# A change to a kernel

A Trainium2 kernel in raw Bass. Each change is traced through the code before it is run; then its result is given, and at the end why.

## The inputs

From the reference program:

~~~python
kernel_name = 'mk_cond_seq_d2_seqx_r2_1e7950'
~~~

The reference program's inputs, by name, type and shape:

~~~text
x: float32 [32, 128, 512]
cond_2048: float32 [32, 1024]
mask_BxS_ff1: float32 [32, 128]
mask_BxSx1_fk1: float32 [32, 128, 1]
L0_cond_norm_w: float32 [512]
L0_cond_norm_b: float32 [512]
L0_cond_q_w: float32 [512, 512]
L0_cond_q_b: float32 [512]
L0_cond_k_w: float32 [512, 512]
L0_cond_k_b: float32 [512]
L0_cond_v_w: float32 [512, 512]
L0_cond_v_b: float32 [512]
L0_cond_emb_w: float32 [1024, 1024]
L0_cond_emb_b: float32 [1024]
L0_cond_sb_norm_w: float32 [512]
L0_cond_sb_norm_b: float32 [512]
L0_cond_out_w: float32 [512, 512]
L0_cond_out_b: float32 [512]
L1_cond_ln_w: float32 [512]
L1_cond_ln_b: float32 [512]
L1_cond_Wq: float32 [512, 512]
L1_cond_bq: float32 [512]
L1_cond_Wk: float32 [512, 512]
L1_cond_bk: float32 [512]
L1_cond_Wv: float32 [512, 512]
L1_cond_bv: float32 [512]
L1_cond_W_emb: float32 [1024, 1024]
L1_cond_b_emb: float32 [1024]
L1_cond_ln2_w: float32 [512]
L1_cond_ln2_b: float32 [512]
L1_cond_W_out: float32 [512, 512]
L1_cond_b_out: float32 [512]
~~~

## The kernel

This version passes the check below. Parts that the changes do not touch are left out, as marked.

~~~python
from contextlib import ExitStack
import concourse.bass as bass
# ... lines 3 to 9 stand in the diff
P = 128
# ... lines 11 to 17 stand in the diff
    def __add__(self, n):
        return At(self.reg, self.const + n)
    def value(self):
        return self.const if self.reg is None else self.reg + self.const
class Stage:
    always = None
    def __init__(self, sem, first=0):
        self.sem, self.first = sem, first
def done(stage, at):
    if at.reg is None and at.const < stage.first:
        return stage.always
    return stage.sem, (at + (1 - stage.first)).value()
def landed(stage, group, slot):
    if group.reg is None and group.const < 0:
        return stage[slot].always
    return stage[slot].sem, group.value() * (16 // GROUP) + 16
def build(nc, t, out):
    B, T, D = t["x"].shape
    TE = t["cond_2048"].shape[1]
    C = D // P
    KE = TE // P
    N = GROUP * P
    G = B // GROUP
    assert T == P and B % (2 * GROUP) == 0 and 4 * B == P
# ... lines 42 to 51 left out
             mask=t["mask_BxSx1_fk1"].rearrange("b s o -> b (s o)")),
    ]
    H0, H1 = layers[0]["H"], layers[1]["H"]
# ... lines 55 to 61 stand in the diff
            return ctx.enter_context(nc.sbuf_tensor(name, shape, dt))
        def sem(name):
            return ctx.enter_context(nc.semaphore(name))
        def chunks(ap):
            return ap.rearrange("p (c n) -> p c n", c=C)
# ... lines 67 to 69 left out
        k_t = room[:, 0, :].rearrange("p (s n) -> p s n", s=2)
        prob_t = room[:, 3, :].rearrange("p (g n) -> p g n", g=HC0)
        place = [{j: j for j in range(4)}, {WK: WQ, WV: WK, WQ: WV, WO: WO}]
        hi = [{j: w_hi[:, p] for j, p in place[l].items()} for l in range(2)]
        lo = [{j: w_lo[:, p] for j, p in place[l].items()} for l in range(2)]
        col = sb("col", [P, 2, 6, C])
        NW, NBI, W2, B2, QB, KB = range(6)
        wide = sb("bias_wide", [P, 5, D])
# ... lines 78 to 87 stand in the diff
        ones_32nd = sb("ones_32nd", [P, P])
        norm_b_32 = sb("norm_b_32", [P, C, 32])
        pick = sb("pick", [P, 2 * B])
# ... lines 91 to 94 left out
        xt_hi = sb("xt_hi", [P, 2, C, N], F32R)
        xt_lo = sb("xt_lo", [P, 2, C, N], F32R)
        q_t = sb("q_t", [P, 2, C * N])
# ... lines 98 to 115 left out
        raw = [{j: [halves[1 + j][:, i] for i in range(2)] for j in (WQ, WK, WV)},
               {j: [halves[r][:, i] for i in range(2)] for j, r in ((WK, 1), (WV, 2), (WQ, 1), (WO, 3))}]
        raw[0][WO] = [q_t[:, 1, :].rearrange("p (c n) -> p c n", c=C // 2), v_s[:, 1]]
        cond_rows = v_s[0:B, 0].rearrange("p a b -> p (a b)")
        tanh_rows = z_s[0:B].rearrange("p a n -> p (a n)")
        silu_rows = yn[0:B].rearrange("p a n -> p (a n)")
        mask_rows = [z_a[0:B, l * P:(l + 1) * P] for l in range(2)]
        mask_tmp = [z_a[0:B, 2 * P:4 * P], th[0:B, 0:2 * P]]
# ... lines 124 to 129 left out
        bank = [ctx.enter_context(nc.psum_tensor(f"bank{i}", [P, D], F32)) for i in range(8)]
        FIRST = dict(X=(0, 1), PT=(4, 5), Q=(6, 7), K=(0, 1), V=(3, 4), PV=(7, 7), Y=(2, 2), H=(6, 7), O=(5, 6))
        SECOND = dict(X=(0, 1), K=(6, 7), V=(0, 6), Q=(2, 4), KT=(2, 4), QT=(3, 3), KV=(4, 4), Y=(5, 1), H=(3, 7), O=(5, 7))
        MIXED = FIRST | dict(K=(6, 7), V=(0, 1), Q=(3, 4))
        LAST_OUT = dict(O=(None, 1))
        k_exp = q_t
# ... lines 136 to 146 left out
        rec0 = sb("rec0", [P, 2, H0])
        once = sem("once")
# ... lines 149 to 156 stand in the diff
        eb1_in = sem("eb1_in")
        emb_in = [[sem(f"emb_in{l}_{k}") for k in range(KE // (1 + l))] for l in range(2)]
        emb_pe, emb_dve, film_pe, film_dve = (sem(n) for n in ("emb_pe", "emb_dve", "film_pe", "film_dve"))
        EMB_SUMS = (2, 4, 5)
        spread, bias_pe, bias_act, bias_sum_pe, bias_dve = (
            sem(n) for n in ("spread", "bias_pe", "bias_act", "bias_sum_pe", "bias_dve"))
        TURN = {(0, WQ): 1, (0, WK): 2, (0, WV): 3, (1, WK): 4, (1, WV): 5, (1, WQ): 6}
# ... lines 164 to 168 left out
        def stages(names, first=0):
            return {n: Stage(sem(n), first) for n in names.split()}
        s = stages("stats aggr rstd_a rstd_b neg_mean xn_full xn_turned xt_high xt_low "
                   "ka_pe kb_pe ka_out kb_out v_pe v_add v_mask mask_now qk_pe pv "
                   "y_norm stats2 aggr2 rstd2_a rstd2_b neg_mean2 yn_full h_pe z_a_full z_full tanh_full s_full "
                   "s_high s_low o_pe o_out res_full y_pe")
        s |= stages("pa_pe pb_pe pa_out pb_out masked0 masked1 masked2 masked3 neg0 neg1 neg2 neg3 "
                    "exp0 exp1 exp2 exp3 rec pt_pe0 pt_pe1 pt_pe2 pt_pe3 pt_out0 pt_out1 pt_out2 pt_out3 pv_out")
# ... lines 177 to 182 stand in the diff
            return At(None, i * GROUP) if 0 <= i < 2 * G else None
        def second(i):
            return None if pair(i) is None else pair(i) + 1
# ... lines 186 to 188 left out
        def loop(eng, step, first, last, recount=None):
# ... lines 190 to 199 left out
        LAST0 = At(None, B - 1)
        def sequence(dram, at):
            if at.reg is None:
                return dram[at.const]
            return dram[bass.ds(at.value(), 1)].rearrange("o t d -> (o t) d")
        def film_of(l, i, at):
            at = at + (-B * l)
            if at.reg is None:
                v = film_ab[:, l, i, :, at.const:at.const + 1]
            else:
                v = film_ab[:, l, i, :, bass.ds(at.value(), 1)]
            return v.broadcast_to([P, C, P])
        block = ctx.enter_context(nc.Block())
        @block.sync
        def _(sp):
            def load_col(l, i, name, signal):
                v = layers[l]["b"][name] if isinstance(name, int) else layers[l][name]
                sp.dma_start(col[:, l, i, :], v.rearrange("(c p) -> p c", p=P),
# ... lines 218 to 221 left out
            def load_wide(l, j, row):
                sp.dma_start(wide[:, row, :], layers[l]["b"][j].rearrange("(o n) -> o n", o=1).broadcast_to([P, D])
# ... lines 224 to 232 left out
            def load_emb_bias(l, signal):
                for h in range(2):
                    sp.dma_start(emb_bias[l][h * B:(h + 1) * B, :],
                                 layers[l]["eb"][h * D:(h + 1) * D].rearrange("(o n) -> o n", o=1).broadcast_to([B, D])
                                 ).then_inc(signal, 16)
            def load_front(l, n):
                for b in range(GROUP):
                    if l == 1 and n.reg is None:
                        sp.wait_ge(*landed(s["stored"], n + (-B), b))
                    sp.wait_ge(*done(s["xn_full"], n + (b - 2)))
# ... lines 243 to 253 stand in the diff
            def store(l, at, b):
                sp.wait_ge(*done(s["o_out"], at))
                sp.dma_start(sequence(dst[l], at + (-B * l)), x_out[:, b, :]).then_inc(s["stored"][b].sem, 16)
            def start():
# ... lines 258 to 260 left out
                for l in range(2):
                    sp.dma_start(mask_rows[l], layers[l]["mask"]).then_inc(mask_in, 16)
                load_weight(0, WK)
                sp.dma_start(cond_rows, t["cond_2048"]).then_inc(cond_in, 16)
                load_weight(0, WV)
                for i, name in ((QB, WQ), (KB, WK), (W2, "w2"), (B2, "b2")):
# ... lines 267 to 272 left out
                load_weight(0, WO)
                for j in (WQ, WK):
# ... lines 275 to 292 stand in the diff
                load_emb_bias(1, eb1_in)
            def step0(i, n, f, k, late, slot):
# ... lines 295 to 309 left out
                if i == 0:
                    sp.wait_ge(emb_pe, 2 * KE)
# ... lines 312 to 317 stand in the diff
            def step_mixed(i, n, f, k, late, slot):
                load_front(1, n)
# ... lines 320 to 325 stand in the diff
            def step1(i, n, f, k, late, slot):
                if n:
                    load_front(1, n)
                if k:
                    load_back(1, k, 0)
                if late:
# ... lines 332 to 337 stand in the diff
            loop(sp, step0, *LOOPS[0])
            steps(sp, step0, (G - 3, G - 2))
# ... lines 340 to 348 left out
        def _(pool):
            pool.memset(ident[:], 0.0).then_inc(once, 1)
            pool.wait_ge(once, 1)
            pool.affine_select(out=ident[:], in_=ident[:], compare_op=ALU.not_equal, fill=1.0, base=0,
# ... lines 353 to 367 stand in the diff
                pool.nop(nofuse=True)
                pool.tensor_scalar(v[:, 8:9], v[:, 7:8], EPS, None, ALU.add).then_inc(s[a_in].sem, 1)
# ... lines 370 to 376 left out
                pool.tensor_scalar(dst_ap, src_ap, v[:, 10:11], v[:, 9:10], ALU.add, ALU.mult
# ... lines 378 to 385 left out
            def v_mask(f, slot, b):
                at = f + b
                now = mask_col[:, at.const:at.const + 1] if at.reg is None else mask_col[:, bass.ds(at.value(), 1)]
# ... lines 389 to 395 left out
            def add_shift(l, k, b):
                pool.wait_ge(*done(s["z_a_full"], k + b))
                pool.wait_ge(*done(s["s_full"], k + (b - 2)))
                pool.tensor_tensor(chunks(z_s[:, b, :]), chunks(z_a[:]), film_of(l, 1, k + b), ALU.add
                                   ).then_inc(s["z_full"].sem, 1)
            def residual(l, k, b):
                pool.wait_ge(*landed(s["res_in"], k, b))
                pool.tensor_tensor(x_res[:, b, :], x_res[:, b, :], wide[:, OUT_BIAS[l], :], ALU.add
                                   ).then_inc(s["res_full"].sem, 1)
            def start():
# ... lines 406 to 409 left out
                pool.wait_ge(mask_ready, 1)
# ... lines 411 to 452 left out
            pool.wait_ge(consts, 1)
# ... lines 454 to 461 left out
        def _(act):
            act.wait_ge(consts, 1)
            def high_part(l, j, some=range(C)):
                act.wait_ge(w_in[l][j], 32)
                act.wait_ge(norm_in[l], 16 * 2)
                if l == 1:
                    act.wait_ge(*done(s[{WK: "pb_pe", WV: "kb_pe", WQ: "v_pe", WO: "o_pe"}[j]], LAST0))
                for c in some:
# ... lines 470 to 472 left out
                    else:
                        act.activation(hi[l][j][:, c], a, ACT.Identity, scale=col[:, l, NW, c:c + 1]
                                       ).then_inc(w_high[l][j], 1)
            def bias_part_out(l, j, b):
                n = TURN[l, j]
# ... lines 478 to 481 left out
            def xt_high(n, slot, b):
                act.wait_ge(*done(s["xn_turned"], n + b))
                act.activation(xt_hi[:, slot, :, b * P:(b + 1) * P], chunks(bank[FIRST["X"][b]][:]), ACT.Copy
                               ).then_inc(s["xt_high"].sem, 1)
            def q_out(f, slot, pair):
                act.wait_ge(*done(s["pa_pe" if pair == 0 else "pb_pe"], f))
                act.wait_ge(*done(s["qk_pe"], f + (-GROUP - 1)))
                from_bank = bank[FIRST["Q"][pair]][:].rearrange("p (c n) -> p c n", c=2)
                qv = chunks(q_t[:, slot, :])
                for j in range(2):
# ... lines 492 to 505 stand in the diff
                for g in some:
                    act.wait_ge(*done(s[f"neg{g}"], k + b))
                    for c in range(C):
                        i, h = C * g + c, HC0 * c + g
                        last = act.activation(prob[:, b, i, :], prob[:, b, i, :], ACT.Exp, bias=neg_max[:, b, i:i + 1],
                                              accum_out=row_sum[:, b, h:h + 1])
                    last.then_inc(s[f"exp{g}"].sem, 1)
            def prob_turned(k, b, some):
                act.wait_ge(*done(s["pv"], k + (b - 1)))
                for g in some:
                    act.wait_ge(*done(s[f"pt_pe{g}"], k + b))
                    act.activation(prob_t[:, g, :], bank[FIRST["PT"][g % 2]][:], ACT.Copy).then_inc(s[f"pt_out{g}"].sem, 1)
            def y_t_out(k, b):
                act.wait_ge(*done(s["pv"], k + b))
                act.wait_ge(*done(s["y_pe"], k + (b - 1)))
                act.activation(y_t[:], bank[FIRST["PV"][b]][:], ACT.Copy).then_inc(s["pv_out"].sem, 1)
# ... lines 522 to 530 left out
            def k_exps(f, slot, pair):
                act.wait_ge(*done(s[f"kmax{pair}"], f))
                act.wait_ge(*done(s["krec"], f + (-2 * GROUP)))
                v = k_exp[:, slot, pair * D:(pair + 1) * D].rearrange("p (g n) -> p g n", n=P)
                for i in range(2 * GROUP):
                    last = act.activation(v[:, i, :], v[:, i, :], ACT.Exp, bias=k_max[:, pair, i:i + 1],
# ... lines 537 to 542 left out
            def kt_out(k, b):
                act.wait_ge(*done(s["kt_pe"], k + b))
                act.wait_ge(*done(s["pv"], k + (b - GROUP)))
                act.activation(k_tok[b], bank[SECOND["KT"][b]][:], ACT.Copy).then_inc(s["kt_out"].sem, 1)
            def qt_out(k, b):
                act.wait_ge(*done(s["qk_pe"], k + b))
                act.wait_ge(*done(s["y_pe"], k + (b - GROUP)))
                act.activation(q_feat[b], bank[SECOND["QT"][b]][:], ACT.Copy).then_inc(s["qt_out"].sem, 1)
            def start():
# ... lines 552 to 556 left out
                high_part(0, WK)
                bias_part_out(0, WK, 3)
                high_part(0, WV)
                act.wait_ge(bias_dve, 1)
                q_out(f, 0, 0)
                q_out(f, 0, 1)
                bias_part_out(0, WV, 2)
                high_part(0, WO)
# ... lines 565 to 572 stand in the diff
                if late:
                    tanh(late + (-1), 1)
                exps(k, 0, (0,))
# ... lines 576 to 588 left out
                prob_turned(k, 0, (3,))
                exps(k, 1, (1,))
# ... lines 591 to 602 stand in the diff
                prob_turned(k, 1, (2, 3))
                if i == G - 2:
                    high_part(1, WK, (2, 3))
# ... lines 606 to 612 left out
            def step_mixed(i, n, f, k, late, slot):
                tanh(late + (-1), 1)
# ... lines 615 to 627 stand in the diff
                exps(k, 1, (1,))
                bias_part_out(1, WQ, 1)
# ... lines 630 to 645 left out
            def step1(i, n, f, k, late, slot):
                if k:
# ... lines 648 to 650 left out
                    qt_out(k, 0)
                    if i == G:
# ... lines 653 to 664 stand in the diff
                if k:
                    tanh(k, 0)
# ... lines 667 to 686 left out
        def _(dve):
            dve.wait_ge(consts, 1)
            def spread_norm_b(l):
                dve.wait_ge(norm_in[l], 16 * 2)
# ... lines 691 to 712 stand in the diff
                    last = dve.scalar_tensor_tensor(out=lo[l][j][:, c], in0=raw[l][j][c // 2][:, c % 2],
                                                    scalar=0.5 if j == WO else col[:, l, NW, c:c + 1],
                                                    in1=hi[l][j][:, c].bitcast(F32), op0=ALU.mult, op1=ALU.subtract)
                if C - 1 in some:
                    last.then_inc(w_split[l][j], 1)
            def bias_col(l, j, i, b):
                dve.wait_ge(par_in[l], PARS[l])
                dve.wait_ge(bias_sum_pe, TURN[l, j])
                dve.tensor_tensor(col[:, l, i, :], col[:, l, i, :], bank[b][:, 0:C], ALU.add).then_inc(bias_dve, 1)
            def bias_wide(l, j, row, b):
                dve.wait_ge(par_in[l], PARS[l])
                dve.wait_ge(bias_sum_pe, TURN[l, j])
                dve.tensor_tensor(wide[:, row, :], wide[:, row, :], bank[b][:], ALU.add).then_inc(bias_dve, 1)
            def embed_sum(l, part, b):
                done_pe = (KE, KE + 4, 2 * KE)[l + part]
                dve.wait_ge(emb_pe, done_pe)
                if part == 1:
                    dve.wait_ge(emb_dve, EMB_SUMS[1])
                    dve.tensor_tensor(emb_sum[1], bank[b][:], emb_sum[1], ALU.add).then_inc(emb_dve, 1)
# ... lines 732 to 736 left out
                dve.tensor_tensor(emb_sum[l][0:2 * B], bank[b][0:2 * B, :], emb_bias[l][0:2 * B, :], ALU.add
                                  ).then_inc(emb_dve, 1)
                dve.tensor_copy(emb_sum[l][2 * B:4 * B], bank[b][2 * B:4 * B, :]).then_inc(emb_dve, 1)
            def film(l, b):
                per_col = lambda i: col[:, l, i, :].rearrange("p (c o) -> p c o", o=1).broadcast_to([P, C, B])
                scale, shift = (bank[b][:, i * C * B:(i + 1) * C * B].rearrange("p (c b) -> p c b", b=B) for i in range(2))
                dve.wait_ge(film_pe, l + 1)
                dve.wait_ge(par_in[l], PARS[l])
                for i, p in enumerate((W2, B2)):
                    dve.scalar_tensor_tensor(out=film_ab[:, l, i], in0=scale, scalar=1.0, in1=per_col(p),
                                             op0=ALU.add, op1=ALU.mult).then_inc(film_dve, 1)
                dve.wait_ge(film_dve, 3 * l + 2)
                dve.tensor_tensor(film_ab[:, l, 1], film_ab[:, l, 1], shift, ALU.add).then_inc(film_dve, 1)
# ... lines 750 to 759 left out
            def xt_low(n, slot, b):
                dve.wait_ge(*done(s["xt_high"], n + b))
                hs = xt_hi[:, slot, :, b * P:(b + 1) * P]
                dve.tensor_tensor(xt_lo[:, slot, :, b * P:(b + 1) * P], chunks(bank[FIRST["X"][b]][:]), hs.bitcast(F32),
                                  ALU.subtract).then_inc(s["xt_low"].sem, 1)
            def softmax(k, b, some):
                if 0 in some:
                    dve.wait_ge(*landed(s["mask_row_in"], k, b))
                row = mask_row[:, b, :].rearrange("p (o n) -> p o n", o=1).broadcast_to([P, HC0, P])
                for c in some:
                    heads = slice(HC0 * c, HC0 * (c + 1))
                    dve.wait_ge(*done(s["qk_pe"], k + b))
                    dve.wait_ge(*done(s[f"pt_pe{c}"], k + (b - 2)))
                    dve.tensor_tensor(prob[:, b, heads, :], bank[c][:].rearrange("p (r n) -> p r n", r=HC0), row,
                                      ALU.add).then_inc(s[f"masked{c}"].sem, 1)
# ... lines 775 to 781 left out
            def v_add(l, bk, f, slot, b):
                dve.wait_ge(*done(s["v_pe"], f + b))
                dve.wait_ge(*done(s["pv"], f + (b - 2 * GROUP)))
                dve.tensor_tensor(v_s[:, slot, b, :], bank[bk["V"][b]][:], wide[:, VALUE_BIAS[l], :], ALU.add
                                  ).then_inc(s["v_add"].sem, 1)
            def y_norm(l, k, kslot, b):
# ... lines 788 to 790 left out
                if l == 0:
                    dve.wait_ge(*done(s["rec"], k + b))
                    yb, h, rc = bank[FIRST["Y"][b]], H0, rec0[:, b, :]
                else:
                    dve.wait_ge(*done(s["qrec"], k + b))
                    yb, h, rc = bank[SECOND["Y"][b]], H1, q_rec[:, kslot, b, :]
                hv = lambda ap: ap.rearrange("p (h e) -> p h e", h=h)
                dve.tensor_tensor(hv(y_s[:]), hv(yb[:]),
                                  rc.rearrange("p (h o) -> p h o", o=1).broadcast_to([P, h, D // h]),
# ... lines 800 to 802 left out
            def film_scale(l, k, b):
                dve.wait_ge(*done(s["h_pe"], k + b))
                dve.wait_ge(*done(s["z_full"], k + (b - 1)))
                dve.tensor_tensor(chunks(z_a[:]), chunks(bank[(FIRST, SECOND)[l]["H"][b]][:]), film_of(l, 0, k + b),
                                  ALU.mult).then_inc(s["z_a_full"].sem, 1)
            def silu(k, b):
# ... lines 809 to 811 left out
                dve.scalar_tensor_tensor(out=s_s[:], in0=th[:], scalar=1.0, in1=z_s[:, b, :],
                                         op0=ALU.add, op1=ALU.mult).then_inc(s["s_full"].sem, 1)
            def s_low_part(k, b):
                dve.wait_ge(*done(s["s_high"], k + b))
                dve.wait_ge(*done(s["o_pe"], k + (b - 2)))
                dve.tensor_tensor(s_lo[:, b, :], s_s[:], s_hi[:, b, :].bitcast(F32), ALU.subtract
                                  ).then_inc(s["s_low"].sem, 1)
            def output(bk, at, b):
                dve.wait_ge(*done(s["o_pe"], at + b))
                dve.wait_ge(*done(s["res_full"], at + b))
# ... lines 822 to 828 stand in the diff
            def k_inverse(f, slot):
                for pair in range(2):
# ... lines 831 to 834 left out
            def q_add(bk, f, b):
                dve.wait_ge(*done(s["q_pe"], f + b))
                dve.wait_ge(*done(s["qsub"], f + (b - 1)))
                dve.tensor_tensor(q_tmp[:], bank[bk["Q"][b]][:], wide[:, QUERY_BIAS, :], ALU.add).then_inc(s["q_add"].sem, 1)
            def q_soft(f, slot, b):
# ... lines 840 to 843 left out
                dve.wait_ge(*done(s["qk_pe"], f + (b - 2 * GROUP)))
                dve.wait_ge(*done(s["qsum"], f + (b - 2 * GROUP)))
                dve.tensor_tensor(q_exp[:, slot, b, :].rearrange("p (h e) -> p h e", h=H1), qv,
                                  q_max[:].rearrange("p (h o) -> p h o", o=1).broadcast_to([P, H1, DH1]),
                                  ALU.subtract).then_inc(s["qsub"].sem, 1)
            def q_sums(f, slot, b):
                dve.wait_ge(*done(s["qexp"], f + b))
                dve.wait_ge(*done(s["qrec"], f + (b - 1)))
                dve.tensor_reduce(q_sum[:], q_exp[:, slot, b, :].rearrange("p (h e) -> p h e", h=H1), AX.X, ALU.add
# ... lines 853 to 856 left out
            def kv_out(k, kslot, b):
# ... lines 858 to 860 left out
                for h in range(2):
                    q2 = slice(DH1 * h, DH1 * (h + 1))
                    rc = k_rec[q2, kslot].rearrange("p a (j g) -> p (a j) g", g=GROUP)[:, :, b:b + 1]
                    last = dve.tensor_tensor(chunks(kv_blocks[b])[q2, :, q2], chunks(bank[SECOND["KV"][b]][:])[q2, :, q2],
                                             rc.broadcast_to([DH1, C, DH1]), ALU.mult)
                last.then_inc(s["att_out"].sem, 1)
            def start():
# ... lines 868 to 872 left out
                dve.wait_ge(mask_pe, 1)
                dve.tensor_copy(mask_col[:], bank[4][:, 0:2 * B]).then_inc(mask_ready, 1)
                low_part(0, WQ)
                cut_mask(0)
                low_part(0, WK)
                bias_col(0, WQ, QB, 5)
                low_part(0, WV)
                bias_col(0, WK, KB, 5)
# ... lines 881 to 885 left out
                dve.scalar_tensor_tensor(out=silu_rows, in0=tanh_rows, scalar=1.0, in1=cond_rows,
                                         op0=ALU.add, op1=ALU.mult).then_inc(cond_dve, 1)
                bias_wide(0, WV, VALUE_BIAS[0], 5)
                dve.wait_ge(bias_dve, TURN[0, WV])
                v_add(0, FIRST, pair(0), 0, 0)
                dve.wait_ge(cond_pe, 1)
                dve.tensor_scalar(silu_cond.rearrange("p k b -> p (k b)"), bank[2][:, 0:KE * B], 0.5, None, ALU.mult
                                  ).then_inc(cond_dve, 1)
                v_add(0, FIRST, pair(0), 0, 1)
# ... lines 895 to 897 left out
            def step0(i, n, f, k, late, slot):
# ... lines 899 to 913 left out
                if late:
                    output(FIRST, late + (-1), 1)
# ... lines 916 to 922 left out
                v_add(0, FIRST, f, slot, 0)
                if i == 0:
# ... lines 925 to 931 stand in the diff
                    low_part(1, WK, (0, 1))
                silu(k, 0)
# ... lines 934 to 939 left out
                v_add(0, FIRST, f, slot, 1)
                if i == G - 2:
                    low_part(1, WK, (2, 3))
                    low_part(1, WV)
                output(FIRST, k, 0)
                if i == 0:
                    film(1, 6)
            def step_mixed(i, n, f, k, late, slot):
                film_scale(0, late + (-1), 1)
                softmax(k, 0, (0, 1))
                silu(late + (-1), 1)
                softmax(k, 0, (2,))
                s_low_part(late + (-1), 1)
                softmax(k, 0, (3,))
                stats1(n, 0)
# ... lines 955 to 960 stand in the diff
                sums_inverse(k, 0)
                y_norm(0, k, 1 - slot, 0)
                sums_inverse(k, 1)
                dve.wait_ge(bias_dve, TURN[1, WV])
# ... lines 965 to 974 left out
                dve.wait_ge(bias_dve, TURN[1, WQ])
                q_add(MIXED, f, 0)
                q_soft(f, slot, 0)
                output(FIRST, k, 0)
# ... lines 979 to 981 left out
            def step1(i, n, f, k, late, slot):
# ... lines 983 to 989 left out
                elif late:
                    output(SECOND, late + (-1), 1)
# ... lines 992 to 997 left out
                if f:
                    k_soft(f, slot, 0)
# ... lines 1000 to 1002 left out
                if f:
                    k_soft(f, slot, 1)
                if n:
                    stats1(n, 1)
                if f:
                    v_add(1, SECOND, f, slot, 0)
# ... lines 1009 to 1013 left out
                if f:
                    q_add(SECOND, f, 0)
# ... lines 1016 to 1050 left out
        def _(pe):
            pe.wait_ge(consts, 1)
# ... lines 1053 to 1057 left out
            def recount(reg, shift):
                for b, those in before.items():
                    before[b] = tuple((sm, At(reg, at.const + shift)) for sm, at in those)
            def times(signal, n):
                return Stage(signal), At(None, n - 1)
            def need(l, j):
                pe.wait_ge(w_split[l][j], 1)
            def bias_part(l, j, b):
                claim(b, times(bias_act, TURN[l, j]))
# ... lines 1067 to 1072 left out
            def bias_sum(l, j, b, as_column):
                n = TURN[l, j]
                claim(b, times(bias_dve, n))
# ... lines 1076 to 1084 left out
            def embed(l, some, b, sums):
                claim(b, times(emb_dve, sums))
                pe.wait_ge(cond_dve, 2)
                for k in some:
                    ring = len(emb_in[l])
                    pe.wait_ge(emb_in[l][k % ring], 16 * (k // ring + 1))
                    for h in range(2):
                        q = (2 * (k % 2) + h) * B
                        last = pe.matmul(bank[b][q:q + B, :], silu_cond[:, k, :], emb_w[l][k][:, h * D:(h + 1) * D],
                                         start=(k - some[0] < 2), stop=(some[-1] - k < 2), tile_position=(0, q))
                    last.then_inc(emb_pe, 1)
            def film(l, b):
                claim(b, times(film_dve, 3 * (l + 1)))
                pe.wait_ge(emb_dve, EMB_SUMS[2 * l])
                for k in range(2 * C):
                    last = pe.matmul(bank[b][:, k * B:(k + 1) * B], emb_sum[l][:, (k % C) * P:(k % C + 1) * P],
                                     pick[:, (k // C) * B:(k // C + 1) * B], start=True, stop=True)
                last.then_inc(film_pe, 1)
            def turn(n, b):
                claim(FIRST["X"][b], (s["xt_low"], n + b))
                pe.wait_ge(*done(s["xn_full"], n + b))
                for c in range(C):
                    last = pe.transpose(bank[FIRST["X"][b]][:, c * P:(c + 1) * P], xn[:, b, c * P:(c + 1) * P], ident[:])
# ... lines 1108 to 1112 left out
            def project(l, f, slot, w, pair, to, sm, reader):
                claim(to, (s[reader], f))
                pe.wait_ge(*done(s["xt_low"], f + (GROUP - 1)))
# ... lines 1116 to 1129 stand in the diff
                for kc in range(C):
                    last = three(bank[to][:], xt_hi[:, slot, kc, b * P:(b + 1) * P], xt_lo[:, slot, kc, b * P:(b + 1) * P],
                                 hi[l][w][:, kc, :], lo[l][w][:, kc, :], kc == 0, kc == C - 1)
                last.then_inc(s[sm].sem, 1)
            def queries0(f, slot, pair):
                project(0, f, slot, WQ, pair, FIRST["Q"][pair], ("pa_pe", "pb_pe")[pair], ("pa_out", "pb_out")[pair])
            def keys(l, f, slot, pair):
                project(l, f, slot, WK, pair, (FIRST, SECOND)[l]["K"][pair], ("ka_pe", "kb_pe")[pair],
                        ("ka_out", "kb_out")[pair])
# ... lines 1139 to 1142 left out
            def scores(k, kslot, b):
                qv = chunks(q_t[:, kslot, :])
                kv = chunks(k_t[:, kslot, :])
                if b == 0:
                    for n in ("pa_out", "pb_out", "ka_out", "kb_out"):
# ... lines 1148 to 1150 left out
                for c in range(C):
                    for g in range(HC0):
                        rows = slice(DH0 * g, DH0 * (g + 1))
                        last = pe.matmul(bank[g][:, c * P:(c + 1) * P], qv[rows, c, b * P:(b + 1) * P],
                                         kv[rows, c, b * P:(b + 1) * P], start=True, stop=True,
                                         tile_position=(DH0 * g, 0))
                last.then_inc(s["qk_pe"].sem, 1)
            def turn_probs(k, b, some):
                for g in some:
                    to = FIRST["PT"][g % 2]
                    pe.wait_ge(*done(s[f"exp{g}"], k + b))
                    claim(to, (s[f"pt_out{g}"], k + b))
                    for c in range(C):
                        last = pe.transpose(bank[to][:, c * P:(c + 1) * P], prob[:, b, C * g + c, :], ident[:])
                    last.then_inc(s[f"pt_pe{g}"].sem, 1)
            def weigh(k, kslot, b):
                to = FIRST["PV"][b]
# ... lines 1168 to 1178 left out
            def y_rows(k, b):
                to = FIRST["Y"][b]
                claim(to, (s["y_norm"], k + b))
                pe.wait_ge(*done(s["pv_out"], k + b))
                for c in range(C):
                    last = pe.transpose(bank[to][:, c * P:(c + 1) * P], y_t[:, c * P:(c + 1) * P], ident[:])
# ... lines 1185 to 1200 left out
            def turn_k(k, kslot, b):
# ... lines 1202 to 1205 left out
                kv = k_exp[:, kslot, :].rearrange("p (c g n) -> p c g n", c=C, g=GROUP)
# ... lines 1207 to 1209 left out
            def turn_q(k, kslot, b):
# ... lines 1211 to 1215 left out
                last.then_inc(s["qk_pe"].sem, 1)
# ... lines 1217 to 1237 left out
            def start():
# ... lines 1239 to 1242 left out
                pe.wait_ge(mask_in, 32)
                for l in range(2):
                    last = pe.transpose(bank[4][:, l * B:(l + 1) * B], mask_rows[l], ident[0:B, 0:B])
                last.then_inc(mask_pe, 1)
# ... lines 1247 to 1258 left out
                values(0, FIRST, f, 0, 0)
# ... lines 1260 to 1262 left out
                for k in range(KE):
                    last = pe.transpose(bank[2][:, k * B:(k + 1) * B], silu_rows[:, k * P:(k + 1) * P], ident[0:B, 0:B])
                last.then_inc(cond_pe, 1)
                values(0, FIRST, f, 0, 1)
# ... lines 1267 to 1269 left out
            def step0(i, n, f, k, late, slot):
# ... lines 1271 to 1277 left out
                if late:
                    output(0, FIRST, late + (-1), 1)
# ... lines 1280 to 1283 left out
                if i == G - 3:
                    bias_part(1, WK, 6)
# ... lines 1286 to 1291 left out
                values(0, FIRST, f, slot, 0)
                if i == 0:
                    embed(1, range(4, KE), 6, EMB_SUMS[2])
                if i == G - 3:
                    bias_sum(1, WK, 6, True)
# ... lines 1297 to 1304 left out
                values(0, FIRST, f, slot, 1)
                if i == 0:
                    need(0, WO)
                output(0, FIRST, k, 0)
# ... lines 1309 to 1311 left out
                    film(1, 6)
                    claim(6, *kept)
# ... lines 1314 to 1320 stand in the diff
                scores(k, 1 - slot, 1)
                output(0, FIRST, late + (-1), 1)
# ... lines 1323 to 1339 left out
                output(0, FIRST, k, 0)
                turn_yn(0, k, 1)
                queries1(MIXED, f, slot, 1)
            def step1(i, n, f, k, late, slot):
# ... lines 1344 to 1347 left out
                if late and i != G:
                    output(1, SECOND, late + (-1), 1)
# ... lines 1350 to 1361 left out
                if f:
                    values(1, SECOND, f, slot, 0)
                if k:
                    query(k, 1)
                if f:
                    queries1(SECOND, f, slot, 0)
                if k:
                    turn_yn(1, k, 0)
                if f:
                    values(1, SECOND, f, slot, 1)
                if k:
                    turn_yn(1, k, 1)
                if f:
                    queries1(SECOND, f, slot, 1)
# ... lines 1376 to 1399 left out
    for name, value in inputs.items():
# ... lines 1401 to 1407 left out
~~~

## The check

Each version is built for the chip and then run in the instruction-level simulator with its race detector on. The run must end, and the outputs must be finite and agree with the reference within bounds. A version can fail by a data race, a semaphore race, a deadlock, NaN or inf, wrong values, a read of memory that it has not written, or a refusal by the build. The simulator fills memory that was never written with NaN and refuses most reads of bytes that still belong to an earlier tile. The race detector takes semaphore waits and drains, with what follows from them, as order. Queue order serves between TensorE's matmuls and transposes, except in the row-tile case below; on another engine it does not order a compute instruction's write after an earlier compute instruction's read, whatever the distance. It also counts as data races, when nothing orders them, two engines on one PSUM bank and 32-partition quadrant, reads included; two matmuls from different row tiles of one tiling mode into one bank and quadrant; and two Pool instructions in which different Q7 cores both read or both write the same 16 partitions, the cores being counted from each operand's start partition. A wait on an engine's compute instruction covers its earlier compute instructions. Most reads of SBUF or PSUM bytes last written under another tensor's name are refused, padding included.

## Change 1, to the kernel above

~~~diff
--- before.py
+++ after.py
@@ -3,7 +3,6 @@
 from concourse import mybir
 F32 = mybir.dt.float32
 F32R = mybir.dt.float32r
-BF16 = mybir.dt.bfloat16
 ALU = mybir.AluOpType
 ACT = mybir.ActivationFunctionType
 AX = mybir.AxisListType
@@ -11,7 +10,6 @@
 GROUP = 2
 EPS = 1e-5
 MASKED = -1000000.0
-PART_ROWS = (0, 32, 64)
 class At:
     def __init__(self, reg, const):
         self.reg, self.const = reg, const
@@ -55,7 +53,7 @@
     DH0, DH1 = D // H0, D // H1
     HC0 = P // DH0
     WQ, WK, WV, WO = range(4)
-    mask_bias = nc.dram_tensor("mask_bias", [B, P], F32, kind="Internal").ap()
+    mask_bias = [nc.dram_tensor(f"mask_bias{l}", [B, P], F32, kind="Internal").ap() for l in range(2)]
     middle = nc.dram_tensor("between_layers", [B, T, D], F32, kind="Internal").ap()
     with ExitStack() as ctx:
         def sb(name, shape, dt=F32):
@@ -78,10 +76,8 @@
         VALUE_BIAS, OUT_BIAS, QUERY_BIAS = (0, 3), (1, 4), 2
         film_ab = sb("film_ab", [P, 2, 2, C, B])
         silu_cond = film_ab[:, 1].rearrange("p i c b -> p (i c b)").rearrange("p (k b) -> p k b", k=KE)
-        mask_parts = sb("mask_parts", [B, 3, P], BF16)
         mask_row = sb("mask_row", [P, GROUP, P])
-        mask_wide = sb("mask_wide", [P, B * P], BF16)
-        ones_parts = sb("ones_parts", [P, P], BF16)
+        mask_pair = sb("mask_pair", [P, N])
         mask_col = sb("mask_col", [P, 2 * B])
         mask_now = sb("mask_now", [P, 1])
         ident = sb("ident", [P, P])
@@ -149,8 +145,8 @@
         consts = sem("consts")
         Stage.always = (consts, 1)
         cond_in, cond_act, cond_pe, cond_dve = (sem(f"cond_{n}") for n in ("in", "act", "pe", "dve"))
-        mask_in, mask_cut, mask_saved, mask_moved, mask_pe, mask_ready = (
-            sem(f"mask_{n}") for n in ("in", "cut", "saved", "moved", "pe", "ready"))
+        mask_in, mask_cut, mask_saved, mask_pe, mask_ready = (
+            sem(f"mask_{n}") for n in ("in", "cut", "saved", "pe", "ready"))
         norm_in = [sem(f"norm_in{l}") for l in range(2)]
         par_in = [sem(f"par_in{l}") for l in range(2)]
         PARS = (16 * 8, 16 * 6)
@@ -177,6 +173,7 @@
         s |= stages("kt_pe kt_out qt_out att_out kmax0 kmax1 kexp0 kexp1 krec q_pe q_add qmax qsub qexp qsum qrec", B)
         for n in ("x_in_full", "res_in", "stored", "mask_row_in"):
             s[n] = [Stage(sem(f"{n}{b}")) for b in range(GROUP)]
+        s["mask_pair_in"] = Stage(sem("mask_pair_in"), B)
         src = [t["x"], middle]
         dst = [middle, out]
         def pair(i):
@@ -243,11 +240,18 @@
                     sp.wait_ge(*done(s["stats"], n + (b - 2)))
                     sp.dma_start(x_in[:, b, :], sequence(src[l], n + (b - B * l))).then_inc(s["x_in_full"][b].sem, 16)
             def load_mask(f, b):
-                sp.wait_ge(mask_saved, 16)
+                sp.wait_ge(mask_saved, 32)
                 sp.wait_ge(*done(s["masked3"], f + (b - 2)))
                 at = f + b
-                row = mask_bias[at.const:at.const + 1, :] if at.reg is None else mask_bias[bass.ds(at.value(), 1), :]
+                row = mask_bias[0][at.const:at.const + 1, :] if at.reg is None else mask_bias[0][bass.ds(at.value(), 1), :]
                 sp.dma_start(mask_row[:, b, :], row.broadcast_to([P, P])).then_inc(s["mask_row_in"][b].sem, 16)
+            def load_mask_pair(f):
+                sp.wait_ge(*done(s["kb_out"], f + (-GROUP)))
+                at = f + (-B)
+                flat = mask_bias[1].rearrange("(o b) p -> o (b p)", o=1)
+                row = (flat[:, at.const * P:at.const * P + N] if at.reg is None
+                       else flat[:, bass.ds(at.value() * P, N)])
+                sp.dma_start(mask_pair[:], row.broadcast_to([P, N])).then_inc(s["mask_pair_in"].sem, 16)
             def load_back(l, k, b):
                 sp.wait_ge(*landed(s["stored"], k + (-GROUP), b))
                 sp.dma_start(x_res[:, b, :], sequence(src[l], k + (b - B * l))).then_inc(s["res_in"][b].sem, 16)
@@ -275,18 +279,15 @@
                     sp.wait_ge(bias_pe, TURN[0, j])
                     sp.wait_ge(w_split[0][j], 1)
                     load_emb(0, (4 + 2 * j, 5 + 2 * j))
-                sp.wait_ge(mask_cut, 2)
-                sp.dma_start(mask_bias, mask_tmp[0][:, P:2 * P]).then_inc(mask_saved, 16)
+                sp.wait_ge(mask_cut, 4)
+                for l in range(2):
+                    sp.dma_start(mask_bias[l], mask_tmp[l][:, P:2 * P]).then_inc(mask_saved, 16)
                 load_norm(1)
                 for i, name in ((W2, "w2"), (B2, "b2"), (KB, WK)):
                     load_col(1, i, name, par_in[1])
                 load_wide(1, WQ, QUERY_BIAS)
                 load_wide(1, WV, VALUE_BIAS[1])
                 load_wide(1, WO, OUT_BIAS[1])
-                sp.wait_ge(mask_cut, 8)
-                for j, row in enumerate(PART_ROWS):
-                    sp.dma_start(mask_wide[row:row + 1, :].rearrange("o (b n) -> o b n", b=B),
-                                 mask_parts[:, j, :]).then_inc(mask_moved, 16)
                 for b in range(GROUP):
                     load_mask(pair(0), b)
                 sp.wait_ge(bias_sum_pe, 3)
@@ -312,6 +313,7 @@
                     load_weight(1, WK)
                     load_weight(1, WV)
                 if i == G - 2:
+                    load_mask_pair(n)
                     sp.wait_ge(bias_pe, TURN[1, WK])
                     sp.wait_ge(w_split[1][WK], 1)
                     load_weight(1, WQ)
@@ -320,6 +322,7 @@
                 load_back(0, k, 0)
                 store(0, late, 1)
                 load_back(0, k, 1)
+                load_mask_pair(n)
                 sp.wait_ge(*done(s["pv"], LAST0))
                 load_weight(1, WO)
                 store(0, k, 0)
@@ -332,6 +335,9 @@
                     store(0 if i == G else 1, late, 1)
                 if k:
                     load_back(1, k, 1)
+                if n:
+                    load_mask_pair(n)
+                if k:
                     store(1, k, 0)
             start()
             steps(sp, step0, (0,))
@@ -353,15 +359,8 @@
                                pattern=[[-1, P]], channel_multiplier=1).then_inc(once, 1)
             pool.memset(minus_half[:], -0.5).then_inc(once, 1)
             pool.memset(ones_32nd[:], 1.0 / 32).then_inc(once, 1)
-            pool.memset(ones_parts[:], 0.0).then_inc(once, 1)
-            pool.wait_ge(once, 5)
-            for r0 in PART_ROWS:
-                last = pool.memset(ones_parts[r0:r0 + 1, :], 1.0)
-            last.then_inc(once, 1)
-            pool.wait_ge(once, 6)
-            pool.tensor_tensor(pick[:], ident[:, 0:2 * B], ident[:, 2 * B:4 * B], ALU.add).then_inc(once, 1)
-            pool.wait_ge(once, 7)
-            pool.memset(mask_wide[:], 0.0).then_inc(consts, 1)
+            pool.wait_ge(once, 4)
+            pool.tensor_tensor(pick[:], ident[:, 0:2 * B], ident[:, 2 * B:4 * B], ALU.add).then_inc(consts, 1)
             def rsqrt_norm(b, which, mv, a_in, rs, nm, full, src_ap, dst_ap, at, dst_free):
                 v = stat[:, which, b, :]
                 pool.wait_ge(*done(s[mv], at))
@@ -492,14 +491,14 @@
                     c = 2 * pair + j
                     last = act.activation(qv[:, c, :], from_bank[:, j, :], ACT.Identity, bias=col[:, 0, QB, c:c + 1])
                 last.then_inc(s["pa_out" if pair == 0 else "pb_out"].sem, GROUP)
-            def k_out(l, f, slot, pair):
+            def k_out(f, slot, pair):
                 act.wait_ge(*done(s["ka_pe" if pair == 0 else "kb_pe"], f))
                 act.wait_ge(*done(s["qk_pe"], f + (-GROUP - 1)))
-                from_bank = bank[(FIRST, SECOND)[l]["K"][pair]][:].rearrange("p (c n) -> p c n", c=2)
-                kv = chunks((k_t, k_exp)[l][:, slot, :])
+                from_bank = bank[FIRST["K"][pair]][:].rearrange("p (c n) -> p c n", c=2)
+                kv = chunks(k_t[:, slot, :])
                 for j in range(2):
                     c = 2 * pair + j
-                    last = act.activation(kv[:, c, :], from_bank[:, j, :], ACT.Identity, bias=col[:, l, KB, c:c + 1])
+                    last = act.activation(kv[:, c, :], from_bank[:, j, :], ACT.Identity, bias=col[:, 0, KB, c:c + 1])
                 last.then_inc(s["ka_out" if pair == 0 else "kb_out"].sem, GROUP)
             def exps(k, b, some):
                 act.wait_ge(*done(s["rec"], k + (b - 2)))
@@ -565,8 +564,8 @@
                 act.wait_ge(cond_in, 16)
                 act.activation(tanh_rows, cond_rows, ACT.Tanh, scale=0.5).then_inc(cond_act, 1)
                 act.wait_ge(bias_dve, 2)
-                k_out(0, f, 0, 0)
-                k_out(0, f, 0, 1)
+                k_out(f, 0, 0)
+                k_out(f, 0, 1)
                 for b in range(GROUP):
                     xt_high(pair(1), 1, b)
             def step0(i, n, f, k, late, slot):
@@ -591,12 +590,12 @@
                 if i == G - 3:
                     bias_part_out(1, WK, 6)
                 y_t_out(k, 0)
-                k_out(0, f, slot, 0)
+                k_out(f, slot, 0)
                 prob_turned(k, 1, (0,))
                 exps(k, 1, (2,))
                 prob_turned(k, 1, (1,))
                 exps(k, 1, (3,))
-                k_out(0, f, slot, 1)
+                k_out(f, slot, 1)
                 if i == G - 2:
                     bias_part_out(1, WV, 6)
                     high_part(1, WK, (0, 1))
@@ -615,13 +614,10 @@
                 exps(k, 0, (0,))
                 s_high(late + (-1), 1)
                 exps(k, 0, (1,))
-                act.wait_ge(bias_dve, TURN[1, WK])
-                k_out(1, f, slot, 0)
                 prob_turned(k, 0, (0,))
                 exps(k, 0, (2,))
                 prob_turned(k, 0, (1,))
                 exps(k, 0, (3,))
-                k_out(1, f, slot, 1)
                 prob_turned(k, 0, (2,))
                 exps(k, 1, (0,))
                 prob_turned(k, 0, (3,))
@@ -653,12 +649,10 @@
                         s_high(late + (-1), 1)
                     kt_out(k, 1)
                 if f:
-                    k_out(1, f, slot, 0)
                     k_exps(f, slot, 0)
                 if k:
                     qt_out(k, 1)
                 if f:
-                    k_out(1, f, slot, 1)
                     k_exps(f, slot, 1)
                 if i == G:
                     high_part(1, WO)
@@ -691,22 +685,11 @@
                 dve.tensor_copy(norm_b_32[:], col[:, l, NBI, :].rearrange("p (c o) -> p c o", o=1).broadcast_to([P, C, 32])
                                 ).then_inc(spread, 1)
             def cut_mask(l):
-                n = (0, 2)[l]
                 a, b = (mask_tmp[l][:, i * P:(i + 1) * P] for i in range(2))
                 dve.wait_ge(mask_in, 32)
                 dve.tensor_scalar(a, mask_rows[l], -1.0, 1.0, ALU.mult, ALU.add).then_inc(mask_cut, 1)
-                dve.wait_ge(mask_cut, n + 1)
+                dve.wait_ge(mask_cut, 2 * l + 1)
                 dve.tensor_scalar(b, a, MASKED, None, ALU.mult).then_inc(mask_cut, 1)
-                if l == 0:
-                    return
-                dve.wait_ge(mask_cut, n + 2)
-                dve.tensor_copy(mask_parts[:, 0, :], b).then_inc(mask_cut, 1)
-                dve.wait_ge(mask_cut, n + 3)
-                dve.tensor_tensor(a, b, mask_parts[:, 0, :], ALU.subtract).then_inc(mask_cut, 1)
-                dve.wait_ge(mask_cut, n + 4)
-                dve.tensor_copy(mask_parts[:, 1, :], a).then_inc(mask_cut, 1)
-                dve.wait_ge(mask_cut, n + 5)
-                dve.tensor_tensor(mask_parts[:, 2, :], a, mask_parts[:, 1, :], ALU.subtract).then_inc(mask_cut, 1)
             def low_part(l, j, some=range(C)):
                 for c in some:
                     dve.wait_ge(w_high[l][j], c + 1)
@@ -822,7 +805,19 @@
                 dve.tensor_tensor(x_out[:, b, :], bank[bk["O"][b]][:], x_res[:, b, :], ALU.add
                                   ).then_inc(s["o_out"].sem, 1)
             def k_soft(f, slot, pair):
-                dve.wait_ge(*done(s["ka_out" if pair == 0 else "kb_out"], f))
+                if pair == 0:
+                    dve.wait_ge(s["mask_pair_in"].sem, (f + (-B)).value() * (16 // GROUP) + 16)
+                out = s["ka_out" if pair == 0 else "kb_out"]
+                dve.wait_ge(*done(s["ka_pe" if pair == 0 else "kb_pe"], f))
+                dve.wait_ge(*done(s["qk_pe"], f + (-GROUP - 1)))
+                from_bank = bank[SECOND["K"][pair]][:].rearrange("p (c n) -> p c n", c=2)
+                kv = chunks(k_exp[:, slot, :])
+                for j in range(2):
+                    c = 2 * pair + j
+                    last = dve.scalar_tensor_tensor(out=kv[:, c, :], in0=from_bank[:, j, :], scalar=col[:, 1, KB, c:c + 1],
+                                                    in1=mask_pair[:], op0=ALU.add, op1=ALU.add)
+                last.then_inc(out.sem, GROUP)
+                dve.wait_ge(*done(out, f))
                 dve.wait_ge(*done(s[f"kexp{pair}"], f + (-GROUP)))
                 dve.tensor_reduce(k_max[:, pair, :], k_exp[:, slot, pair * D:(pair + 1) * D].rearrange("p (g n) -> p g n", n=P),
                                   AX.X, ALU.max, negate=True).then_inc(s[f"kmax{pair}"].sem, GROUP)
@@ -925,7 +920,7 @@
                     embed_sum(1, 1, 6)
                 if i == G - 3:
                     bias_col(1, WK, KB, 6)
-                    dve.wait_ge(mask_saved, 16)
+                    dve.wait_ge(mask_saved, 32)
                     dve.wait_ge(film_dve, 3)
                 film_scale(0, k, 0)
                 if i == G - 2:
@@ -955,6 +950,7 @@
                 softmax(k, 1, (0, 1, 2))
                 output(FIRST, late + (-1), 1)
                 softmax(k, 1, (3,))
+                dve.wait_ge(bias_dve, TURN[1, WK])
                 k_soft(f, slot, 0)
                 k_soft(f, slot, 1)
                 stats1(n, 1)
@@ -1116,14 +1112,9 @@
                 for j in range(2):
                     c = 2 * pair + j
                     o = bank[to][:, j * N:(j + 1) * N]
-                    if l == 1:
-                        at = f + (-B)
-                        cols = (mask_wide[:, at.const * P:at.const * P + N] if at.reg is None
-                                else mask_wide[:, bass.ds(at.value() * P, N)])
-                        pe.matmul(o, ones_parts[:], cols, start=True, stop=False)
                     for kc in range(C):
                         last = three(o, hi[l][w][:, kc, c * P:(c + 1) * P], lo[l][w][:, kc, c * P:(c + 1) * P],
-                                     xt_hi[:, slot, kc, :], xt_lo[:, slot, kc, :], kc == 0 and l == 0, kc == C - 1)
+                                     xt_hi[:, slot, kc, :], xt_lo[:, slot, kc, :], kc == 0, kc == C - 1)
                 last.then_inc(s[sm].sem, GROUP)
             def project_rows(l, f, slot, b, w, to, sm, reader):
                 claim(to, (s[reader], f + b))
@@ -1314,7 +1305,6 @@
             def step_mixed(i, n, f, k, late, slot):
                 scores(k, 1 - slot, 0)
                 need(1, WK)
-                pe.wait_ge(mask_moved, 16 * len(PART_ROWS))
                 keys(1, f, slot, 0)
                 keys(1, f, slot, 1)
                 turn_probs(k, 0, (0, 1))
~~~

### Trace

1. The hunks in order.
- Constants: `BF16` and `PART_ROWS` go.
- `mask_bias` becomes a list of two DRAM tensors [B, P].
- SBUF: `mask_parts`, `mask_wide` and `ones_parts` go; `mask_pair` [P, N] fp32 comes.
- Semaphore `mask_moved` goes; stage `mask_pair_in` (first = B) comes.
- SP: `load_mask` waits `mask_saved` 32 and reads `mask_bias[0]`; the new `load_mask_pair` fills `mask_pair`.
- SP start: one wait on `mask_cut` 4, two saves, no `mask_wide` moves.
- SP steps: `load_mask_pair(n)` at i == G-2, in `step_mixed` and in `step1`.
- Pool: the ones/mask memsets go; `pick` now increments `consts`.
- ACT: `k_out` is layer 0 only; its layer 1 calls go from `step_mixed` and `step1`.
- DVE: `cut_mask` is shortened; `k_soft` now evacuates banks `SECOND["K"]` into `k_exp`, adds bias and mask, and increments `ka_out`/`kb_out`.
- DVE: `mask_saved` 32 at G-3; a `bias_dve` wait before `k_soft` in `step_mixed`.
- PE: the mask matmul goes from `project`, the `mask_moved` wait from `step_mixed`.

2. Sizes and trips. `4 * B == P` gives B = 32, and G = 16. `scores` uses C banks of D columns; two pairs of two chunks of N = 256 fill D = 512, so C = 4. In `start`, pair 0 is projected and pair 1 is turned, so step i has k = pair(i), f = pair(i+1), n = pair(i+2), with `late` the second sequence of pair i-1. `step_mixed` is i = 15: k = 30, f = 32, n = 34, late = 29.

3. Pool constants. `once` gets the memset of `ident`, the select, `minus_half` and `ones_32nd`, four in all, and `pool.wait_ge(once, 4)` matches. `pick` reads `ident` after that, and `consts` still gets one increment. This closes.

4. `mask_cut`. Layer 0 gives 1 and 2; layer 1 waits `2 * l + 1` = 3, then gives 4. SP waits 4. The call of `cut_mask(1)` is in left-out lines; in the earlier version its completion was awaited before `load_mask(pair(0), b)`. The earlier position of the SP wait could matter only if a DVE line before that call needs a layer 1 load. No printed line shows that.

5. Is `th` or `z_a` overwritten before the save has read it? Both saves together give 32. SP waits for 32 before it loads `mask_row`; DVE `softmax` waits `mask_row_in` before the step's `film_scale` writes `z_a`; `tanh` on ACT comes later through `z_full`. Waits order these accesses.

6. `mask_pair_in`. For f = 32 the wait is 0 * 8 + 16 = 16; for f = 34 it is 2 * 8 + 16 = 32; for the last pair, 62, it is 30 * 8 + 16 = 256 = 16 * 16. The loader waits `kb_out` at f - 2, value f - 1: for f = 34 that is 33, met only when the pair at 32 raises the count to 34. Only one DMA is in flight on this semaphore, and the previous reader of the single buffer has finished. The DRAM slice ends at 30 * 128 + 256 = 4096 = B * P, in bounds.

7. Operands of the new DVE instruction. `in0` is PSUM, `in1` is SBUF, the scalar is a [P, 1] column and the output is fp32 in SBUF. One PSUM tensor input is what the Trainium skill's PSUM page permits. The output is read by the following `tensor_reduce` after `dve.wait_ge(*done(out, f))`, so the same-engine read is guarded.

8. Who increments `ka_out`? ACT does for f up to 30, then DVE from 32. DVE's `softmax(k, ...)` waits `qk_pe` for k = 30, and PE `scores` waits `ka_out` and `kb_out` first, so ACT's increments precede DVE's. No semaphore race appears here.

9. Does SP's wait at i = 14 block itself? For n = 32 it needs `kb_out` >= 31, from ACT `k_out(f, slot, 1)` with f = 30 in that step. The next SP wait, `w_split[1][WK]`, already required ACT's later `high_part(1, WK, (2, 3))`. So this adds no dependency.

10. Moving the evacuation from ACT to DVE changes when banks 6 and 7 become free. PE's order in `step_mixed` is printed:
- `scores(k, 1 - slot, 0)`
- `keys(1, f, slot, 0)`, into `SECOND["K"][0]` = bank 6
- `keys(1, f, slot, 1)`, into bank 7
- `turn_probs(k, 0, (0, 1))`
- `scores(k, 1 - slot, 1)`
- `output(0, FIRST, late + (-1), 1)`, into `FIRST["O"][1]` = bank 6.

The keys run `claim(to, (s[reader], f))` with reader `ka_out`, so bank 6 is registered as held until `ka_out` covers f = 32, that is `ka_out` >= 33. The output for sequence 29 must therefore wait for it before writing bank 6. The bodies of `claim` and of PE's `output` are left out. The bank follows from the DVE reader, `bank[bk["O"][b]]`, and the wait from the role of `claim` with `before`. Without that wait, PE could overwrite unread keys.

11. Where does DVE raise `ka_out` to 34? Its order in `step_mixed` is:
- `softmax(k, 1, (0, 1, 2))`
- `output(FIRST, late + (-1), 1)`
- `softmax(k, 1, (3,))`
- `dve.wait_ge(bias_dve, TURN[1, WK])`
- `k_soft(f, slot, 0)`, the only place that increments `ka_out` for f = 32.

The DVE output with at = 28, b = 1 begins `dve.wait_ge(*done(s["o_pe"], at + b))`, which is `o_pe` >= 30. Sequences 0 to 28 have given 29; the thirtieth comes from PE's `output(0, FIRST, late + (-1), 1)`.

12. Can something break the cycle? PE's output waits for `ka_out` >= 33; DVE supplies it after its own output; that output waits for PE's output. Both queues are in order for these waits, and SP and ACT raise neither count here: ACT's layer 1 `k_out` calls are gone. In the old code ACT freed bank 6 right after `s_high(late + (-1), 1)` and `exps(k, 0, (1,))`, neither of which needs this PE output. The cycle therefore comes from this change.

13. Remaining places. SP's `load_mask_pair(34)` waits `kb_out` >= 33, from `k_soft(f, slot, 1)`, so it stalls behind the same cycle. In `step1`, K banks 6 and 7 also serve V, H and O, but that step is not reached.

14. Weighing. The semaphore counts, operand types and buffer reuse close as far as printed. The circular wait in `step_mixed` over bank 6 (`ka_out` against `o_pe`) holds on every schedule. The one unseen element is the body of PE's `output`; were its claim absent, PE could overwrite unread keys instead. The forecast is a deadlock at the transition between layers, with PE and DVE waiting on each other.

Verdict before the run: it deadlocks (chance of passing: 3 in 100).

### Result

The version deadlocked.

~~~text
DeadlockException: Deadlock detected!
simulate(): machine quiescent with 6 timeline(s) still parked — deadlock:
  Core 0: DVE waits for PE, PE waits for DVE.
  The program has branches, so an instruction said to be still to come may never run.
  Core 0: DVE is stuck at I-3471 (EventSemaphore, just before kernel.py:805): o_pe (Sem195) is 29 and must be >= 30. PE I-6476 (Matmult, kernel.py:1108) would add 1, but comes 12 instructions after I-6464, where PE is stuck; 14 more instructions would add to it.
  Core 0: PE is stuck at I-6464 (EventSemaphore, just before kernel.py:1106): ka_out (Sem173) is 32 and must be >= 33. DVE I-3483 (TensorScalarPtr, kernel.py:817) would add 2, but comes 8 instructions after I-3471, where DVE is stuck; 5 more instructions would add to it.
  Core 0: PL is stuck at I-1040 (EventSemaphore, just before kernel.py:368): aggr (Sem163) is 35 and must be >= 36. DVE I-3499 (BNStatsAggregate, kernel.py:739) would add 1, but comes 18 instructions after I-3471, where DVE is stuck; 8 more instructions would add to it.
  Core 0: ACT is stuck at I-2226 (Activation, kernel.py:516): pt_pe2 (Sem218) is 30 and must be >= 31. PE I-6482 (Matmult, kernel.py:1155) would add 1, but comes 17 instructions after I-6464, where PE is stuck; 1 more instruction would add to it.
  Core 0: SP is stuck at I-337 (DMACopy, kernel.py:260): o_out (Sem196) is 29 and must be >= 30. DVE I-3472 (TensorTensor, kernel.py:805) would add 1, but comes 1 instruction after I-3471, where DVE is stuck; 14 more instructions would add to it.
~~~

## Trying a fix

Steps 10 to 12 of the trace found this fault. PE is stuck on `ka_out` 32 against 33, DVE on `o_pe` 29 against 30. The repair tried here raises `ka_out` before DVE's sequence 29 `output`; `qk_pe` for sequence 31 already follows both `keys` calls.

~~~diff
--- before.py
+++ after.py
@@ -949,8 +949,8 @@
                 stats1(n, 0)
                 softmax(k, 1, (0, 1, 2))
+                dve.wait_ge(bias_dve, TURN[1, WK])
+                k_soft(f, slot, 0)
                 output(FIRST, late + (-1), 1)
                 softmax(k, 1, (3,))
-                dve.wait_ge(bias_dve, TURN[1, WK])
-                k_soft(f, slot, 0)
                 k_soft(f, slot, 1)
                 stats1(n, 1)
~~~

At its new place `k_soft(f, slot, 0)` needs `ka_pe` for 32, `qk_pe` 30 and the first mask pair, none of which follows PE's blocked output. It then frees bank 6. Bank 7 is freed after `output` and `softmax(k, 1, (3,))`, neither of which needs its next use. The main risk is a second circular wait in `step1`, whose PE order around `keys` is left out; a pass is still the likelier result. Chance of passing: 77 in 100.

The patched version passed the check.

The run confirms that raising `ka_out` before DVE's late `output` removes the circular wait, and that the feared second one in `step1` does not occur; the patched version was not run on a chip. It is a cure, and the mask addition stays on DVE. It gives up DVE's earlier start on that `output` and on `softmax(k, 1, (3,))`. The forecast's "neither of which needs its next use", of bank 7, leaned partly on left-out PE lines, which the pass bears out. No printed line shows another place to mend.

## Why change 1 failed

The deciding rule comes from the code: a queue runs in order, so two queues whose waits each need an increment that stands later in the other never move. In the earlier passing kernel ACT's `k_out(1, f, slot, 0)` emptied bank 6 without needing DVE's `output(FIRST, late + (-1), 1)`. A chip would likely hang too, since the Trainium skill's page on debugging hangs lists unsatisfiable semaphore waits as a cause.

The trace in hindsight. Steps 10 to 12 decided it, and they hold.

Step 13 misplaces SP's stall: SP does not reach the `kb_out` wait of `load_mask_pair(34)`, but is parked earlier, at `store(0, late, 1)`, behind the same cycle. Step 9 is false in "The next SP wait, `w_split[1][WK]`": the next is `sp.wait_ge(bias_pe, TURN[1, WK])`; its conclusion stands. Step 2 is false in "`scores` uses C banks" and in "two pairs of two chunks" filling D: `scores` writes `bank[g]` for `g in range(HC0)`, and one pair of two chunks of N = 256 already fills a bank of D = 512 columns; C = 4 stands.

Step 14 is false in "The one unseen element": the body of `claim` is left out too. Step 10 rested on the unseen bodies of `claim` and PE's `output`, and the reported `ka_out` wait bears it out. Step 4 rested on the unseen place of `cut_mask(1)`; the first run settles it, because that point was passed.

To carry over. When the read that frees a PSUM bank moves from one engine to another, list the next PE use of that bank and check that no earlier wait on the new engine's queue depends on that use, above all in a transition step that mixes two bank maps.
